# A change to a kernel

A Trainium2 kernel in raw Bass. Each change is traced through the code before it is run; then its result is given, and at the end why.

## The inputs

The reference program's inputs, by name, type and shape:

~~~text
L0_attn_x: float32 [8, 512, 256]
L0_attn_Wq: float32 [256, 256]
L0_attn_Wk: float32 [256, 256]
L0_attn_Wv: float32 [256, 256]
L0_attn_Wo: float32 [256, 256]
L0_ffn_wq_gate: int32 [704, 256]
L0_ffn_s_gate: float32 [704]
L0_ffn_wq_up: int32 [704, 256]
L0_ffn_s_up: float32 [704]
L0_ffn_wq_down: int32 [256, 704]
L0_ffn_s_down: float32 [256]
L1_attn_ln_w: float32 [256]
L1_attn_ln_b: float32 [256]
L1_attn_W_in: float32 [256, 1288]
L1_attn_dt_bias: float32 [8]
L1_attn_A_log: float32 [8]
L1_attn_D: float32 [8]
L1_attn_norm_w: float32 [512]
L1_attn_W_out: float32 [512, 256]
L1_attn_fc1_w: float32 [256, 1024]
L1_attn_fc1_b: float32 [1024]
L1_attn_fc2_w: float32 [1024, 256]
L1_attn_fc2_b: float32 [256]
L1_ffn_gate_w: float32 [704, 256]
L1_ffn_up_w: float32 [704, 256]
L1_ffn_down_w: float32 [256, 704]
L1_ffn_gate_s: float32 [704]
L1_ffn_up_s: float32 [704]
L1_ffn_down_s: float32 [256]
~~~

## The kernel

This version passes the check below. Parts that the changes do not touch are left out, as marked.

~~~python
from contextlib import ExitStack
import numpy as np
import concourse.bass as bass
from concourse import mybir
ALU = mybir.AluOpType
ACT = mybir.ActivationFunctionType
F32 = mybir.dt.float32
F16 = mybir.dt.float16
I32 = mybir.dt.int32
P = 128
NB, S, D = 8, 512, 256
KD = D // P
NT = S // P
HID = 704
NPAIR = HID // P
NMIX = NPAIR
NUP = 2 * NPAIR + 1
HALF = P // 2
DI, DXB, NH, HD = 512, 128, 8, 64
NG = 2
GH = NH // NG
INTER = 1024
KI = DI // P
KF = INTER // P
CZ, CX, CDT, CC = 0, DI, DI + 2 * DXB, DI + 2 * DXB + NH
NSMALL = 2 * DXB + NH
WIN = CC + DI
EPS = 1e-5
WS = 64.0
ZERO_POINT = 128.0
DECAY_FLOOR = -110.0
MASKED = -30000.0
SSM_DENOM = float(D) ** 0.5 / S
def at(b, per, k):
    return b * per + k
def plan(names, first):
    count, uses = [0] * 4, {}
    for i, name in enumerate(names):
        uses[name] = (first + i % 4, count[i % 4])
        count[i % 4] += 1
    return uses, {first + j: count[j] for j in range(4)}
X_USES = ([f"{w}{m}" for m in range(KD) for w in "kvq"] + [f"o{i}" for i in range(NT // 2)]
          + [f"tr{m}" for m in range(KD)] + [f"up{t}" for t in range(NUP)] + [f"dn{i}" for i in range(NT // 2)]
          + [f"hs{m}" for m in range(KD)])
SCHED = [("X", "split"), ("Z", "down"), ("X", "qkv"), ("Y", "proj"), ("Y", "gate"), ("X", "out"), ("Y", "decays"),
         ("Y", "seg", 0), ("Y", "seg", 1), ("X", "tr"), ("Y", "seg", 2), ("Y", "seg", 3), ("Y", "fc1"), ("Y", "fc2"),
         ("Y", "pairs", 0), ("X", "up", 0, 4), ("Y", "chunk", 0), ("Y", "pairs", 1), ("X", "up", 4, 6),
         ("Y", "turned", 0), ("Y", "chunk", 1), ("Y", "pairs", 2), ("X", "up", 6, 8), ("Y", "turned", 1),
         ("Y", "chunk", 2), ("Y", "pairs", 3), ("X", "up", 8, 9), ("Y", "turned", 2), ("Y", "chunk", 3),
         ("X", "up", 9, 11), ("Y", "turned", 3), ("Y", "out"), ("X", "down", 0), ("X", "down", 1), ("Y", "tr"),
         ("X", "hat"), ("Y", "up", 0, 11), ("X", "tr2")]
WEIGHT_TURN = {("Y", "proj"): ["up0"], ("Y", "seg", 0): ["dn0"], ("Y", "fc1"): ["win"], ("Y", "pairs", 1): ["fc1"],
               ("Y", "pairs", 2): ["wout"], ("Y", "pairs", 3): ["fc2"], ("Y", "out"): ["up1"], ("Y", "up", 0, 11): ["dn1"]}
Y_PARTS = {"down": lambda: [f"dn{i}" for i in range(NT // 2)],
# ... lines 55 to 61 left out
Y_USES = []
for ch, kind, *arg in [s for s in SCHED if s[0] == "Y"] + [s for s in SCHED if s[0] == "Z"]:
    Y_USES += Y_PARTS[kind](*arg)
XU, XN = plan(X_USES, 0)
YU, YN = plan(Y_USES, 4)
USES = {"X": (XU, XN), "Y": (YU, YN)}
WEIGHTS = [
# ... lines 69 to 72 left out
WIDX = {w[0]: i for i, w in enumerate(WEIGHTS)}
WIDE = ("up0", "win", "up1")
STAGE = max(k * c for n, k, c, _, _ in WEIGHTS if n in WIDE)
def same_stage_before(i):
    users = [j for j in range(i) if (WEIGHTS[j][0] in WIDE) == (WEIGHTS[i][0] in WIDE)]
    return users[-1] + 1 if users else 0
COLS = {"lnw": KD, "lnb": KD, "fc1b": KF, "normw": KI, "sup0": NUP, "sup1": NUP}
ROWS = {"dtb": NH, "alog": NH, "dskip": NH, "sdn0": D, "sdn1": D, "fc2b": D}
def build(nc, ins, out):
    with ExitStack() as ctx:
        def sb(name, shape, dt=F32):
            return ctx.enter_context(nc.sbuf_tensor(name, shape, dt))
        def sem(name):
            return ctx.enter_context(nc.semaphore(name))
        bank = [ctx.enter_context(nc.psum_tensor(f"bank{i}", [P, 512], F32)) for i in range(8)]
# ... lines 88 to 90 left out
        decay = sb("decay", [P, (NT + 1) * NH * P])
        def stage(n, k, c):
            return decay[:, 0:k * c] if n in WIDE else decay[:, STAGE:STAGE + k * c]
        col = {n: sb(f"c_{n}", [P, c]) for n, c in COLS.items()}
        row = {n: sb(f"r_{n}", [P, c]) for n, c in ROWS.items()}
        ident = sb("ident", [P, P])
        allone = sb("allone", [P, P])
        upto = sb("upto", [P, P])
        after = sb("after", [P, P])
        negid = sb("negid", [P, P], F16)
        past = sb("past", [P, GH, P], F16)
        spare = sb("spare", [P, 1])
        half = sb("half", [P, NT])
        eps, ws2_di, ws2_eps = sb("eps", [P, NT]), sb("ws2_di", [P, NT]), sb("ws2_eps", [P, NT])
        zero_point = sb("zero_point", [P, 1])
        normws = sb("normws", [P, KI])
# ... lines 107 to 115 left out
        hsh, hsl = sb("hsh", [P, KD, S], F16), sb("hsl", [P, KD, S], F16)
# ... lines 117 to 121 left out
        dtz = sb("dtz", [P, NT * NH])
        dta, dte, dtu, dtl, dtd, dtq = (sb(n, [P, NT * NH]) for n in ("dta", "dte", "dtu", "dtl", "dtd", "dtq"))
        dt = sb("dt", [P, NT, NH])
        aexp = sb("aexp", [P, NT, NH])
        decs = sb("decs", [P, 3, NT, NH])
        E = decay[:, 0:NT * NH * P].rearrange("p (c h t) -> p c h t", c=NT, h=NH)
        R = decay[:, NT * NH * P:(NT + 1) * NH * P].rearrange("p (h t) -> p h t", h=NH)
        xdt = sb("xdt", [P, 2, NH, HD])
        xw = sb("xw", [P, NH, HD])
        st = sb("st", [P, NG, GH, HD])
        yy = sb("yy", [P, 2, DI])
        sq = sb("sq", [P, DI], F16)
        ss = sb("ss", [P, NT])
# ... lines 135 to 138 left out
        F = {}
# ... lines 140 to 148 left out
        hat = F["X"]["xa"]
# ... lines 150 to 152 left out
        w_hi, w_lo = sem("w_hi"), sem("w_lo")
        consts, masks, aneg_done, normws_done, zp_done = (
            sem(n) for n in ("consts", "masks", "aneg_done", "normws_done", "zp_done"))
        xt_in, xn_in, stored = sem("xt_in"), sem("xn_in"), sem("stored")
        xh_done, xl_done, k_done, kv_done, cum_done, vh_done, vhh_done, vhl_done = (
            sem(n) for n in ("xh_done", "xl_done", "k_done", "kv_done", "cum_done", "vh_done", "vhh_done", "vhl_done"))
        C = {ch: {n: sem(f"{n}_{ch}") for n in (
            "part", "r", "stats", "mv", "ve", "rs", "xa", "th", "tl", "sg", "h", "hh", "hl")} for ch in "XY"}
        (rx2_done, vx_done, vxe_done, vy_done, hsc_done, twice_done, hat_done, x2_done, x2b_done, hs_done, hsh_done,
         hsl_done, bT_done, cT_done, xbn_done, dtz_done, z_done, absz_done, e_done, u_done, l_done, dt_step, dt_done,
         dta_done, a_done, decs_done, R_done, E_done, W_done, xdt_done, xw_done, st_step, st_done, dx_done, yi_done,
         yb_done, y_done, yg_done, ss_done, rms_step, rms_done, ygh_done, ygl_done, gl_done, glh_done, gll_done,
         m_done, yhalf_done, yout_done) = (sem(n) for n in (
             "rx2_done vx_done vxe_done vy_done hsc_done twice_done hat_done x2_done x2b_done hs_done hsh_done "
             "hsl_done bT_done cT_done xbn_done dtz_done z_done absz_done e_done u_done l_done dt_step dt_done "
             "dta_done a_done decs_done R_done E_done W_done xdt_done xw_done st_step st_done dx_done yi_done "
             "yb_done y_done yg_done ss_done rms_step rms_done ygh_done ygl_done gl_done glh_done gll_done "
             "m_done yhalf_done yout_done").split())
        RN = {"X": NT, "Y": NT}
        release = {"X": {}, "Y": {}}
        for m in range(KD):
            release["X"].update({f"k{m}": (k_done, KD, m + 1), f"v{m}": (kv_done, KD, m + 1),
# ... lines 175 to 198 left out
        def wait_before(eng, signal, b, per, k):
            if not isinstance(b, int) or b:
                eng.wait_ge(signal, at(b, per, k - per))
        def filled(eng, ch, name, b):
            k, n = USES[ch][0][name]
            eng.wait_ge(full[k], at(b, USES[ch][1][k], n + 1))
            return bank[k]
        def use(ch, name):
            return USES[ch][0][name][0]
        def per_engine(eng, phases):
            def turn(bx, by, bz):
                for step in SCHED:
                    ch, kind, *arg = step
                    b = {"X": bx, "Y": by, "Z": bz}[ch]
                    if b is not None and (ch, kind) in phases:
                        phases[ch, kind](b, *arg)
                    if isinstance(bx, int) and bx == 0 and "weight" in phases:
                        for name in WEIGHT_TURN.get(step, []):
                            phases["weight"](name)
            turn(0, None, None)
            turn(1, 0, None)
            with eng.Fori(2, NB) as i:
                turn(i, i - 1, i - 2)
            turn(None, NB - 1, NB - 2)
            turn(None, None, NB - 1)
        block = ctx.enter_context(nc.Block())
        @block.sync
        def _(sp):
            def load_x(b):
                wait_before(sp, xl_done, b, 1, 1)
                sp.dma_start(xt[:], ins["xt"][bass.ds(b, 1)].rearrange("o (k p) s -> (o p) k s", p=P)).then_inc(xt_in, 16)
                wait_before(sp, C["X"]["r"], b, RN["X"], NT // 2)
                sp.dma_start(xn[:], ins["x"][bass.ds(b, 1)].rearrange("o (i p) d -> (o p) i d", p=P)).then_inc(xn_in, 16)
            def store(b):
                sp.wait_ge(yout_done, b + 1)
                sp.dma_start(out[bass.ds(b, 1)].rearrange("o (i p) d -> (o p) i d", p=P), yout[:]).then_inc(stored, 16)
            load_x(0)
            for i, (n, k, c, integer, _) in enumerate(WEIGHTS):
                if same_stage_before(i):
                    sp.wait_ge(w_lo, same_stage_before(i))
                dst = stage(n, k, c)
                sp.dma_start(dst.bitcast(I32) if integer else dst, ins[n]).then_inc(w_in[n not in WIDE], 16)
                if n == "up0":
                    for m in COLS:
                        sp.dma_start(col[m][:], ins[m]).then_inc(rows_in, 16)
                    for m in ROWS:
                        sp.dma_start(row[m][:], ins[m].partition_broadcast(P)).then_inc(rows_in, 16)
                if n == "win":
                    load_x(1)
            load_x(2)
            with sp.Fori(3, NB) as b:
                load_x(b)
                store(b - 3)
            for b in range(NB - 3, NB):
                store(b)
            sp.wait_ge(stored, 16 * NB + 1)
        @block.tensor
        def _(pe):
            def fill(ch, name, b):
                k, n = USES[ch][0][name]
                before = [u for u in USES[ch][0] if USES[ch][0][u] == (k, (n - 1) % USES[ch][1][k])][0]
                signal, per, which = release[ch][before]
                if n:
                    pe.wait_ge(signal, at(b, per, which))
                else:
                    wait_before(pe, signal, b, per, which)
                return bank[k]
            def three(dst, lh, ll, rh, rl, first=True, last=True, shared=False):
                nc.tensor.matmul(dst, lh, rh, start=first, stop=False, skip_group_check=shared)
                nc.tensor.matmul(dst, lh, rl, start=False, stop=False, skip_group_check=shared)
                return nc.tensor.matmul(dst, ll, rh, start=False, stop=last, skip_group_check=shared)
            def product(dst, lh, ll, rh, rl, tiles):
                for n, k in enumerate(tiles):
                    last = three(dst, lh(k), ll(k), rh(k), rl(k), n == 0, n == len(tiles) - 1)
                return last
            def chan_tile(dst, w, c0, act_h, act_l, m=P):
                return product(dst, lambda k: hi[w][:, k, c0:c0 + m], lambda k: lo[w][:, k, c0:c0 + m],
                               lambda k: act_h[:, k, :], lambda k: act_l[:, k, :], range(KD))
            def tok_tile(dst, i, act_h, act_l, w, c0, n, tiles):
                return product(dst, lambda k: act_h[:, k, i * P:(i + 1) * P], lambda k: act_l[:, k, i * P:(i + 1) * P],
                               lambda k: hi[w][:, k, c0:c0 + n], lambda k: lo[w][:, k, c0:c0 + n], tiles)
            def transposes(ch, b, names, src):
                for m in range(KD):
                    dst = fill(ch, names[m], b)
                    for i in range(NT):
                        last = nc.tensor.transpose(dst[:, i * P:(i + 1) * P], src[:, i, m * P:(m + 1) * P], ident[:])
                    last.then_inc(full[use(ch, names[m])], 1)
# ... lines 286 to 300 left out
            def attn_out(b):
                if isinstance(b, int) and b == 0:
                    pe.wait_ge(w_lo, WIDX["wo"] + 1)
                for i in range(NT // 2):
                    dst = fill("X", f"o{i}", b)
                    rows_of_two(dst, i, vhh, vhl, "wo", KD, lambda k: pe.wait_ge(vhl_done, at(b, KD, k + 1))
                                ).then_inc(full[use("X", f"o{i}")], 1)
            def x_tr(b):
                pe.wait_ge(C["X"]["xa"], at(b, 1, 1))
                transposes("X", b, ["tr0", "tr1"], F["X"]["xa"])
            def up(ch, w):
                def go(b, a, e):
                    if isinstance(b, int) and b == 0:
                        pe.wait_ge(w_lo, WIDX[w] + 1)
                    pe.wait_ge(C[ch]["tl"], at(b, KD, KD))
                    for t in range(a, e):
                        dst = fill(ch, f"up{t}", b)
                        chan_tile(dst[:], w, t * P, F[ch]["th"], F[ch]["tl"]).then_inc(full[use(ch, f"up{t}")], 1)
                return go
            def down(ch, w, b, i):
                if isinstance(b, int) and b == 0:
                    pe.wait_ge(w_lo, WIDX[w] + 1)
                dst = fill(ch, f"dn{i}", b)
                rows_of_two(dst, i, F[ch]["hh"], F[ch]["hl"], w, NPAIR + 1,
                            lambda k: pe.wait_ge(C[ch]["hl"], at(b, NPAIR + 1, k + 1))).then_inc(
                    full[use(ch, f"dn{i}")], 1)
            def x_down(b, i):
                down("X", "dn0", b, i)
            def z_down(b):
                for i in range(NT // 2):
                    down("Y", "dn1", b, i)
            def x_tr2(b):
                pe.wait_ge(hat_done, at(b, 1, 1))
                transposes("X", b, ["hs0", "hs1"], hat)
            def proj(b):
                if isinstance(b, int) and b == 0:
                    pe.wait_ge(w_lo, len(WEIGHTS))
                pe.wait_ge(hsl_done, at(b, KD, KD))
                dst = fill("Y", "bt", b)
                chan_tile(dst[:], "win", CX + DXB, hsh, hsl).then_inc(full[use("Y", "bt")], 1)
                for j in range(GH):
                    dst = fill("Y", f"ct{j}", b)
                    chan_tile(dst[:], "win", CC + j * P, hsh, hsl).then_inc(full[use("Y", f"ct{j}")], 1)
                for i in range(NT):
                    dst = fill("Y", f"sm{i}", b)
                    tok_tile(dst[:, 0:NSMALL], i, hsh, hsl, "win", CX, NSMALL, range(KD)).then_inc(
                        full[use("Y", f"sm{i}")], 1)
            def decays(b):
                dst = fill("Y", "cum", b)
                pe.wait_ge(a_done, at(b, 1, 1))
                av = aexp[:].rearrange("p c h -> p (c h)")
                nc.tensor.matmul(dst[:, 0:NT * NH], upto[:], av, start=True, stop=True)
                nc.tensor.matmul(dst[:, NT * NH:2 * NT * NH], allone[:], av, start=True, stop=True)
                nc.tensor.matmul(dst[:, 2 * NT * NH:3 * NT * NH], after[:], av, start=True, stop=True).then_inc(
                    full[use("Y", "cum")], 1)
            def gate(b):
                for i in range(NT):
                    dst = fill("Y", f"z{i}", b)
                    tok_tile(dst[:], i, hsh, hsl, "win", CZ, DI, range(KD)).then_inc(full[use("Y", f"z{i}")], 1)
            def seg(b, c):
                for g in range(NG):
                    dst = fill("Y", f"seg{c}_{g}", b)
                    if g == 0:
                        pe.wait_ge(R_done, at(b, NT, c + 1))
                    nc.tensor.matmul(dst[:], after[:], R[:, g * GH:(g + 1) * GH, :], start=True, stop=False)
                    nc.tensor.matmul(dst[:], negid[:], past[:], start=False, stop=True).then_inc(
                        full[use("Y", f"seg{c}_{g}")], 1)
            def pairs(b, c):
                tok_part = slice(c * P, (c + 1) * P)
                for g in range(NG):
                    dst = fill("Y", f"g{c}_{g}", b)
                    if g == 0:
                        pe.wait_ge(cT_done, at(b, GH, GH))
                        pe.wait_ge(bT_done, at(b, 1, 1))
                    part = slice(g * HD, (g + 1) * HD)
                    nc.tensor.matmul(dst[:], bT[part, tok_part], cT[part, :, tok_part], start=True, stop=True).then_inc(
                        full[use("Y", f"g{c}_{g}")], 1)
            def chunk(b, c):
                tok_part = slice(c * P, (c + 1) * P)
                dst = fill("Y", f"yi{c}", b)
                pe.wait_ge(xdt_done, at(b, NT, c + 1))
                pe.wait_ge(W_done, at(b, NT * NG, (c + 1) * NG))
                for h in range(NH):
                    last = nc.tensor.matmul(dst[:, h * HD:(h + 1) * HD], E[:, c, h, :], xdt[:, c % 2, h, :],
                                            start=True, stop=True)
                last.then_inc(full[use("Y", f"yi{c}")], 1)
                if c < NT - 1:
                    dst = fill("Y", f"ds{c}", b)
                    pe.wait_ge(xw_done, at(b, NT - 1, c + 1))
                    pe.wait_ge(xbn_done, at(b, NT, c + 1))
                    nc.tensor.matmul(dst[:], xbn[:, c, DXB:2 * DXB], xw[:].rearrange("p h d -> p (h d)"),
                                     start=True, stop=True).then_inc(full[use("Y", f"ds{c}")], 1)
                if c:
                    dst = fill("Y", f"yx{c}", b)
                    pe.wait_ge(st_done, at(b, NT - 1, c))
                    d4 = dst[:].rearrange("p (g j d) -> p g j d", g=NG, j=GH)
                    for j in range(GH):
                        last = nc.tensor.matmul(d4[:, :, j, :], cT[:, j, tok_part], st[:, :, j, :],
                                                start=True, stop=True)
                    last.then_inc(full[use("Y", f"yx{c}")], 1)
            def turned(b, c):
                dst = fill("Y", f"ty{c}", b)
                pe.wait_ge(yg_done, at(b, NT, c + 1))
                for k in range(KI):
                    last = nc.tensor.transpose(dst[:, k * P:(k + 1) * P], yy[:, c % 2, k * P:(k + 1) * P], ident[:])
                last.then_inc(full[use("Y", f"ty{c}")], 1)
            def fc1(b):
                for t in range(KF):
                    dst = fill("Y", f"f{t}", b)
                    chan_tile(dst[:], "fc1", t * P, hsh, hsl).then_inc(full[use("Y", f"f{t}")], 1)
            def fc2(b):
                for i in range(NT // 2):
                    dst = fill("Y", f"m{i}", b)
                    rows_of_two(dst, i, glh, gll, "fc2", KF, lambda k: pe.wait_ge(gll_done, at(b, KF, k + 1))
                                ).then_inc(full[use("Y", f"m{i}")], 1)
            def y_out(b):
                for i in range(NT):
                    dst = fill("Y", f"o{i // 2}", b) if i % 2 == 0 else dst
                    pe.wait_ge(ygl_done, at(b, NT, i + 1))
                    last = tok_tile(dst[:, i % 2 * D:(i % 2 + 1) * D], i, ygh, ygl, "wout", 0, D, range(KI))
                    if i % 2:
                        last.then_inc(full[use("Y", f"o{i // 2}")], 1)
            def y_tr(b):
                pe.wait_ge(C["Y"]["xa"], at(b, 1, 1))
                transposes("Y", b, ["tq0", "tq1"], F["Y"]["xa"])
            pe.wait_ge(masks, 5)
            pe.wait_ge(w_lo, WIDX["wqkv"] + 1)
            per_engine(pe, {
                ("X", "qkv"): qkv, ("X", "out"): attn_out, ("X", "tr"): x_tr, ("X", "up"): up("X", "up0"),
                ("X", "down"): x_down, ("X", "tr2"): x_tr2, ("Y", "proj"): proj, ("Y", "gate"): gate,
                ("Y", "decays"): decays, ("Y", "seg"): seg, ("Y", "pairs"): pairs, ("Y", "chunk"): chunk,
                ("Y", "turned"): turned, ("Y", "fc1"): fc1, ("Y", "fc2"): fc2, ("Y", "out"): y_out,
                ("Y", "tr"): y_tr, ("Y", "up"): up("Y", "up1"), ("Z", "down"): z_down})
        @block.scalar
        def _(act):
            def weight(name):
                i = WIDX[name]
                n, k, c, integer, scale = WEIGHTS[i]
                act.wait_ge(w_in[n not in WIDE], 16 * sum((w[0] in WIDE) == (n in WIDE) for w in WEIGHTS[:i + 1]))
                src, dst = stage(n, k, c), hi[n][:].rearrange("p k c -> p (k c)")
                if n == "wout":
# ... lines 442 to 450 left out
                last.then_inc(w_hi, 1)
            def split(b):
                act.wait_ge(xt_in, at(b, 16, 16))
                nc.scalar.copy(xh[:], xt[:]).then_inc(xh_done, 1)
            def qkv(b):
                for m in range(KD):
                    src = filled(act, "X", f"k{m}", b)
# ... lines 458 to 461 left out
            def split_tr(ch, names):
                def go(b):
                    for m in range(KD):
                        src = filled(act, ch, names[m], b)
                        nc.scalar.copy(F[ch]["th"][:, m, :], src[:]).then_inc(C[ch]["th"], 1)
                return go
            def up(ch, scales):
                def go(b, a, e):
                    f = F[ch]
                    for t in range(a, e):
                        p0, p1 = (0, P) if t < 2 * NPAIR else (HALF, P)
                        pair = t // 2 if t < 2 * NPAIR else NPAIR
                        if t % 2 == 0:
                            src = filled(act, ch, f"up{t}", b)
                            if pair:
                                act.wait_ge(C[ch]["h"], at(b, NPAIR + 1, pair))
                            if t < 2 * NPAIR:
                                nc.scalar.activation(f["sg"][:], src[:], ACT.Silu,
                                                     scale=col[scales][:, t:t + 1]).then_inc(C[ch]["sg"], 1)
                            else:
                                nc.scalar.activation(f["sg"][HALF:P, :], src[0:HALF, :], ACT.Silu,
                                                     scale=col[scales][0:HALF, t:t + 1]).then_inc(C[ch]["sg"], 1)
                        if t % 2 or t == 2 * NPAIR:
                            act.wait_ge(C[ch]["h"], at(b, NPAIR + 1, pair + 1))
                            nc.scalar.copy(f["hh"][p0:P, pair, :], f["h32"][p0:P, pair % 2, :]).then_inc(C[ch]["hh"], 1)
                return go
            def x_tr2(b):
                for m in range(KD):
                    src = filled(act, "X", f"hs{m}", b)
                    nc.scalar.activation(hs32[:, m, :], src[:], ACT.Identity, bias=col["lnb"][:, m:m + 1],
                                         scale=col["lnw"][:, m:m + 1]).then_inc(hs_done, 1)
            def proj(b):
                src = filled(act, "Y", "bt", b)
                nc.scalar.activation(bT[:], src[:], ACT.Copy, scale=1 / WS).then_inc(bT_done, 1)
                for j in range(GH):
                    src = filled(act, "Y", f"ct{j}", b)
                    nc.scalar.activation(cT[:, j, :], src[:], ACT.Copy, scale=1 / WS).then_inc(cT_done, 1)
                for i in range(NT):
                    src = filled(act, "Y", f"sm{i}", b)
                    nc.scalar.activation(xbn[:, i, :], src[:, 0:2 * DXB], ACT.Copy, scale=1 / WS).then_inc(xbn_done, 1)
                act.preload_act_table_set("natural_log_exp_and_others")
                act.wait_ge(absz_done, at(b, 1, 1))
                nc.scalar.activation(dte[:], dta[:], ACT.Exp, scale=-1.0).then_inc(e_done, 1)
                act.wait_ge(u_done, at(b, 1, 1))
                nc.scalar.activation(dtl[:], dtu[:], ACT.Ln).then_inc(l_done, 1)
            def decays(b):
                src = filled(act, "Y", "cum", b)
                nc.scalar.activation(decs[:].rearrange("p w c h -> p (w c h)"), src[:, 0:3 * NT * NH], ACT.Exp).then_inc(
                    decs_done, 1)
            def gate(b):
                for i in range(NT):
                    src = filled(act, "Y", f"z{i}", b)
                    nc.scalar.activation(zs[:, i, :], src[:], ACT.Silu, scale=1 / WS).then_inc(z_done, 1)
            def seg(b, c):
                for g in range(NG):
                    src = filled(act, "Y", f"seg{c}_{g}", b)
                    nc.scalar.activation(E[:, c, g * GH:(g + 1) * GH, :].rearrange("p h t -> p (h t)"), src[:],
                                         ACT.Exp).then_inc(E_done, 1)
# ... lines 520 to 546 left out
        def _(dve):
# ... lines 548 to 571 left out
            def low(out, src, high):
                return v.tensor_tensor(out, src, high, ALU.subtract)
# ... lines 574 to 589 left out
            def split(b):
                dve.wait_ge(xh_done, at(b, 1, 1))
                low(xl[:], xt[:], xh[:]).then_inc(xl_done, 1)
# ... lines 593 to 618 left out
            def split_tr(ch, names):
                def go(b):
                    for m in range(KD):
                        dve.wait_ge(C[ch]["th"], at(b, KD, m + 1))
                        low(F[ch]["tl"][:, m, :], bank[use(ch, names[m])][:], F[ch]["th"][:, m, :]).then_inc(
                            C[ch]["tl"], 1)
                return go
            def up(ch, scales):
                def go(b, a, e):
                    f = F[ch]
                    for t in range(a, e):
                        if t % 2 == 0 and t < 2 * NPAIR:
                            continue
                        pair = t // 2
                        p0 = 0 if t < 2 * NPAIR else HALF
                        src = filled(dve, ch, f"up{t}", b)
                        dve.wait_ge(C[ch]["sg"], at(b, NPAIR + 1, pair + 1))
                        if pair >= 2:
                            dve.wait_ge(C[ch]["hl"], at(b, NPAIR + 1, pair - 1))
                        v.scalar_tensor_tensor(out=f["h32"][p0:P, pair % 2, :], in0=src[p0:P, :],
                                               scalar=col[scales][p0:P, t:t + 1], in1=f["sg"][p0:P, :],
                                               op0=ALU.mult, op1=ALU.mult).then_inc(C[ch]["h"], 1)
                return go
# ... lines 642 to 650 left out
            def x_down(b, i):
                down("X", "sdn0", b, i)
                if i:
                    norm_stats("X", b, 1)
# ... lines 655 to 661 left out
            def x_hat(b):
                dve.wait_ge(hsc_done, at(b, 1, 1))
                normed("X", hat, hsc, hat_done)
                dve.wait_ge(twice_done, at(b, 1, 1))
                normed("X", x2, twice, x2_done)
# ... lines 667 to 672 left out
            def proj(b):
                for i in range(NT):
                    src = filled(dve, "Y", f"sm{i}", b)
                    dve.wait_ge(xbn_done, at(b, NT, i + 1))
                    v.scalar_tensor_tensor(out=dtz[:, i * NH:(i + 1) * NH], in0=src[:, 2 * DXB:NSMALL], scalar=1 / WS,
                                           in1=row["dtb"][:], op0=ALU.mult, op1=ALU.add).then_inc(dtz_done, 1)
                dve.wait_ge(dtz_done, at(b, NT, NT))
                v.scalar_tensor_tensor(out=dta[:], in0=dtz[:], scalar=-1.0, in1=dtz[:], op0=ALU.mult,
                                       op1=ALU.max).then_inc(absz_done, 1)
                dve.wait_ge(e_done, at(b, 1, 1))
                v.tensor_scalar(dtu[:], dte[:], 1.0, None, ALU.add).then_inc(u_done, 1)
                dve.wait_ge(u_done, at(b, 1, 1))
                v.tensor_scalar(dtd[:], dtu[:], -1.0, None, ALU.add).then_inc(dt_step, 1)
                dve.wait_ge(dt_step, at(b, 9, 1))
                v.tensor_scalar(dtq[:], dtd[:], -0.5, 1.0, ALU.mult, ALU.add).then_inc(dt_step, 1)
                dve.wait_ge(dt_step, at(b, 9, 2))
                v.tensor_tensor(dtq[:], dtq[:], dtd[:], ALU.mult).then_inc(dt_step, 1)
                dve.wait_ge(dt_step, at(b, 9, 3))
                dve.wait_ge(l_done, at(b, 1, 1))
                v.tensor_tensor(dtq[:], dtq[:], dtl[:], ALU.max).then_inc(dt_step, 1)
                dve.wait_ge(dt_step, at(b, 9, 4))
                v.tensor_tensor(dtq[:], dtq[:], dtd[:], ALU.min).then_inc(dt_step, 1)
                dve.wait_ge(dt_step, at(b, 9, 5))
                v.tensor_scalar(dtd[:], dtd[:], 1e-30, None, ALU.add).then_inc(dt_step, 1)
                dve.wait_ge(dt_step, at(b, 9, 6))
                v.reciprocal(dtd[:], dtd[:]).then_inc(dt_step, 1)
                dve.wait_ge(dt_step, at(b, 9, 7))
                v.scalar_tensor_tensor(out=dtq[:], in0=dtq[:], scalar=1e-30, in1=dtd[:], op0=ALU.add,
                                       op1=ALU.mult).then_inc(dt_step, 1)
                dve.wait_ge(dt_step, at(b, 9, 8))
                v.tensor_tensor(dtq[:], dtq[:], dte[:], ALU.mult).then_inc(dt_step, 1)
                dve.wait_ge(dt_step, at(b, 9, 9))
                v.scalar_tensor_tensor(out=dt[:].rearrange("p c h -> p (c h)"), in0=dtz[:], scalar=0.0, in1=dtq[:],
                                       op0=ALU.max, op1=ALU.add).then_inc(dt_done, 1)
                dve.wait_ge(dt_done, at(b, 1, 1))
                v.tensor_tensor(dta[:].rearrange("p (c h) -> p c h", c=NT), dt[:],
                                aneg[:].unsqueeze(1).to_broadcast([P, NT, NH]), ALU.mult).then_inc(dta_done, 1)
                dve.wait_ge(dta_done, at(b, 1, 1))
                v.tensor_scalar(aexp[:].rearrange("p c h -> p (c h)"), dta[:], DECAY_FLOOR, None, ALU.max).then_inc(
                    a_done, 1)
            def pairs(b, c):
                for g in range(NG):
                    src = filled(dve, "Y", f"g{c}_{g}", b)
                    dve.wait_ge(E_done, at(b, NT * NG, c * NG + g + 1))
                    w = E[:, c, g * GH:(g + 1) * GH, :].rearrange("p h t -> p (h t)")
                    v.tensor_tensor(w, src[:], w, ALU.mult).then_inc(W_done, 1)
            def chunk(b, c):
                if c < NT - 1:
                    dve.wait_ge(decs_done, at(b, 1, 1))
                    src = filled(dve, "Y", f"ds{c}", b)
                    for g in range(NG):
                        part = slice(g * HD, (g + 1) * HD)
                        own = src[part, g * GH * HD:(g + 1) * GH * HD].rearrange("p (j d) -> p j d", j=GH)
                        if c == 0:
                            last = v.tensor_copy(st[part, g, :, :], own)
                        else:
                            filled(dve, "Y", f"yx{c}", b)
                            dve.wait_ge(st_done, at(b, NT - 1, c))
                            v.tensor_tensor(st[part, g, :, :], st[part, g, :, :],
                                            decs[part, 1, c, g * GH:(g + 1) * GH].unsqueeze(2).to_broadcast([HD, GH, HD]),
                                            ALU.mult).then_inc(st_step, 1)
                            dve.wait_ge(st_step, at(b, (NT - 2) * NG, (c - 1) * NG + g + 1))
                            last = v.tensor_tensor(st[part, g, :, :], st[part, g, :, :], own, ALU.add)
                    last.then_inc(st_done, 1)
                y = yy[:, c % 2, :]
                src = filled(dve, "Y", f"yi{c}", b)
                dve.wait_ge(dx_done, at(b, NT, c + 1))
                v.tensor_tensor(y, src[:], y, ALU.add).then_inc(yi_done, 1)
                if c:
                    src = filled(dve, "Y", f"yx{c}", b)
                    s3 = src[:].rearrange("p (h d) -> p h d", h=NH)
                    v.tensor_tensor(s3, s3, decs[:, 0, c, :].unsqueeze(2).to_broadcast([P, NH, HD]),
                                    ALU.mult).then_inc(yb_done, 1)
                    dve.wait_ge(yb_done, at(b, NT - 1, c))
                    dve.wait_ge(yi_done, at(b, NT, c + 1))
                    v.tensor_tensor(y, src[:], y, ALU.add).then_inc(y_done, 1)
                    dve.wait_ge(y_done, at(b, NT - 1, c))
                dve.wait_ge(yi_done, at(b, NT, c + 1))
                dve.wait_ge(z_done, at(b, NT, c + 1))
                v.tensor_tensor(y, y, zs[:, c, :], ALU.mult).then_inc(yg_done, 1)
            def turned(b, c):
                dve.wait_ge(ygh_done, at(b, NT, c + 1))
                tok_part = slice(c * P, (c + 1) * P)
                low(ygl[:, :, tok_part], bank[use("Y", f"ty{c}")][:].rearrange("p (k t) -> p k t", k=KI),
                    ygh[:, :, tok_part]).then_inc(ygl_done, 1)
            def fc1(b):
                for t in range(KF):
                    dve.wait_ge(gl_done, at(b, KF, t + 1))
                    v.tensor_copy(glh[:, t, :], gl32[:, t % 2, :]).then_inc(glh_done, 1)
            def fc2(b):
                dve.wait_ge(x2b_done, at(b, 1, 1))
                for i in range(NT // 2):
# ... lines 765 to 783 left out
            weight("wo")
            dve.wait_ge(rows_in, 16 * (len(COLS) + len(ROWS)))
            v.tensor_scalar(normws[:], col["normw"][:], WS, None, ALU.mult).then_inc(normws_done, 1)
            dve.wait_ge(aneg_done, 1)
            v.tensor_scalar(aneg[:], aneg[:], -1.0, None, ALU.mult).then_inc(aneg_done, 1)
            per_engine(dve, {
                "weight": weight, ("X", "split"): lambda b: None if isinstance(b, int) and b == 0 else split(b),
                ("X", "qkv"): qkv, ("X", "out"): attn_out, ("X", "tr"): split_tr("X", ["tr0", "tr1"]),
                ("X", "up"): up("X", "sup0"), ("X", "down"): x_down, ("X", "hat"): x_hat, ("X", "tr2"): x_tr2,
                ("Y", "proj"): proj, ("Y", "pairs"): pairs, ("Y", "chunk"): chunk, ("Y", "turned"): turned,
                ("Y", "fc1"): fc1, ("Y", "fc2"): fc2, ("Y", "out"): y_out, ("Y", "tr"): split_tr("Y", ["tq0", "tq1"]),
                ("Y", "up"): up("Y", "sup1"), ("Z", "down"): z_down})
        @block.gpsimd
        def _(pool):
            g = nc.gpsimd
            for tile, value in ((ident, 0.0), (upto, 1.0), (after, 1.0), (negid, 0.0), (past, 1.0)):
                g.memset(tile[:], value).then_inc(consts, 1)
            pool.wait_ge(consts, 11)
            g.affine_select(out=ident[:], in_=ident[:], pattern=[[-1, P]], compare_op=ALU.not_equal, fill=1.0, base=0,
                            channel_multiplier=1).then_inc(masks, 1)
            g.affine_select(out=upto[:], in_=upto[:], pattern=[[1, P]], compare_op=ALU.is_ge, fill=0.0, base=0,
                            channel_multiplier=-1).then_inc(masks, 1)
            g.affine_select(out=after[:], in_=after[:], pattern=[[-1, P]], compare_op=ALU.is_gt, fill=0.0, base=0,
                            channel_multiplier=1).then_inc(masks, 1)
            g.affine_select(out=negid[:], in_=negid[:], pattern=[[-1, P]], compare_op=ALU.not_equal, fill=MASKED,
                            base=0, channel_multiplier=1).then_inc(masks, 1)
            g.affine_select(out=past[:], in_=past[:], pattern=[[0, GH], [-1, P]], compare_op=ALU.is_gt, fill=0.0,
                            base=0, channel_multiplier=1).then_inc(masks, 1)
            pool.wait_ge(masks, 5)
            pool.wait_ge(rows_in, 16 * (len(COLS) + len(ROWS)))
            def inv_root(ch, b, turn):
                f, c = F[ch], C[ch]
                pool.wait_ge(c["mv"], at(b, 2, turn + 1))
                g.tensor_tensor(f["ve"][:], f["mv"][:, :, 1], eps[:], ALU.add).then_inc(c["ve"], 1)
                pool.wait_ge(c["ve"], at(b, 2, turn + 1))
                g.tensor_tensor(f["rs"][:], f["ve"][:], half[:], ALU.pow).then_inc(c["rs"], 1)
            def qkv(b):
                for m in range(KD):
                    pool.wait_ge(vhh_done, at(b, KD, m + 1))
                    g.tensor_tensor(vhl[:, m, :], vh32[:, m, :], vhh[:, m, :], ALU.subtract).then_inc(vhl_done, 1)
            def up(ch):
                def go(b, a, e):
                    f = F[ch]
                    for t in range(a, e):
                        if t % 2 == 0 and t < 2 * NPAIR:
                            continue
                        pair = t // 2
                        p0 = 0 if t < 2 * NPAIR else HALF
                        pool.wait_ge(C[ch]["hh"], at(b, NPAIR + 1, pair + 1))
                        if p0:
                            pool.wait_ge(C[ch]["hl"], at(b, NPAIR + 1, pair))
                        g.tensor_tensor(f["hl"][p0:P, pair, :], f["h32"][p0:P, pair % 2, :], f["hh"][p0:P, pair, :],
                                        ALU.subtract).then_inc(C[ch]["hl"], 1)
                        if p0:
                            pool.wait_ge(C[ch]["hl"], at(b, NPAIR + 1, pair + 1))
                return go
            def x_down(b, i):
                if i == 0:
                    return
# ... lines 843 to 854 left out
                g.tensor_tensor(hsc[:], f["rs"][:], vy[:], ALU.mult).then_inc(hsc_done, 1)
            def x_hat(b):
                pool.wait_ge(x2_done, at(b, 1, 1))
                g.tensor_tensor(x2[:], x2[:], row["fc2b"][:].unsqueeze(1).to_broadcast([P, NT, D]), ALU.add).then_inc(
                    x2b_done, 1)
            def seg(b, c):
                pool.wait_ge(a_done, at(b, 1, 1))
                if c:
                    filled(pool, "Y", f"seg{c - 1}_{NG - 1}", b)
                g.tensor_tensor(R, aexp[:, c, :].unsqueeze(2).to_broadcast([P, NH, P]),
                                upto[:].unsqueeze(1).to_broadcast([P, NH, P]), ALU.mult).then_inc(R_done, 1)
            def chunk(b, c):
                x3 = xbn[:, c, 0:DXB].rearrange("p (g o d) -> p g o d", g=NG, o=1).to_broadcast([P, NG, GH, HD])
                if c == 0:
                    pool.wait_ge(xbn_done, at(b, NT, NT))
                    pool.wait_ge(dt_done, at(b, 1, 1))
                if c >= 2:
                    filled(pool, "Y", f"yi{c - 2}", b)
                    pool.wait_ge(xw_done, at(b, NT - 1, c - 1))
                g.tensor_tensor(xdt[:, c % 2].rearrange("p (g j) d -> p g j d", g=NG), x3,
                                dt[:, c, :].rearrange("p (g j o) -> p g j o", g=NG, o=1).to_broadcast([P, NG, GH, HD]),
                                ALU.mult).then_inc(xdt_done, 1)
                if c >= 2:
                    filled(pool, "Y", f"ty{c - 2}", b)
                    pool.wait_ge(ss_done, at(b, NT, c - 1))
                g.tensor_tensor(yy[:, c % 2, :].rearrange("p (g j d) -> p g j d", g=NG, j=GH), x3,
                                row["dskip"][:].rearrange("p (g j o) -> p g j o", g=NG, o=1).to_broadcast(
                                    [P, NG, GH, HD]), ALU.mult).then_inc(dx_done, 1)
                if c < NT - 1:
                    if c:
                        filled(pool, "Y", f"ds{c - 1}", b)
                    pool.wait_ge(xdt_done, at(b, NT, c + 1))
                    pool.wait_ge(decs_done, at(b, 1, 1))
                    g.tensor_tensor(xw[:], xdt[:, c % 2], decs[:, 2, c, :].unsqueeze(2).to_broadcast([P, NH, HD]),
                                    ALU.mult).then_inc(xw_done, 1)
            def turned(b, c):
                if c < NT - 1:
                    return
# ... lines 893 to 897 left out
                g.tensor_tensor(rms[:], rms[:], half[:], ALU.pow).then_inc(rms_done, 1)
            def fc1(b):
                for t in range(KF):
                    pool.wait_ge(glh_done, at(b, KF, t + 1))
                    g.tensor_tensor(gll[:, t, :], gl32[:, t % 2, :], glh[:, t, :], ALU.subtract).then_inc(gll_done, 1)
            per_engine(pool, {
                ("X", "qkv"): qkv, ("X", "out"): lambda b: inv_root("X", b, 0), ("X", "up"): up("X"),
                ("X", "down"): x_down, ("X", "hat"): x_hat, ("Y", "seg"): seg, ("Y", "chunk"): chunk,
                ("Y", "turned"): turned, ("Y", "fc1"): fc1, ("Y", "out"): lambda b: inv_root("Y", b, 0),
                ("Y", "up"): up("Y"), ("Z", "down"): lambda b: inv_root("Y", b, 1)})
def ktiles(w):
    k, c = w.shape
    if k % P:
        w = np.concatenate([w[:k // P * P], np.zeros((P - k % P, c), w.dtype), w[k // P * P:]])
    return np.ascontiguousarray(w.reshape(-1, P, c).transpose(1, 0, 2)).reshape(P, -1)
def up_order(gate, up):
    parts = []
    for t in range(NPAIR):
        parts += [gate[t * P:(t + 1) * P], up[t * P:(t + 1) * P]]
    return np.concatenate(parts + [gate[NPAIR * P:], up[NPAIR * P:]])
def columns(v):
    return np.ascontiguousarray(v.reshape(-1, P).T)
def kernel(**inputs):
# ... lines 921 to 941 left out
    ins = {n: nc.dram_tensor(f"in_{n}", v.shape, mybir.dt.from_np(v.dtype), kind="ExternalInput").ap()
           for n, v in arrays.items()}
    out = nc.dram_tensor("out", (NB, S, D), F32, kind="ExternalOutput").ap()
# ... lines 945 to 948 left out
~~~

## The check

Each version is built for the chip and then run in the instruction-level simulator with its race detector on. The run must end, and the outputs must be finite and agree with the reference within bounds. A version can fail by a data race, a semaphore race, a deadlock, NaN or inf, wrong values, a read of memory that it has not written, or a refusal by the build. The simulator fills memory that was never written with NaN and refuses most reads of bytes that still belong to an earlier tile.

## Change 1, to the kernel above

~~~diff
--- before.py
+++ after.py
@@ -42,8 +42,8 @@
 X_USES = ([f"{w}{m}" for m in range(KD) for w in "kvq"] + [f"o{i}" for i in range(NT // 2)]
           + [f"tr{m}" for m in range(KD)] + [f"up{t}" for t in range(NUP)] + [f"dn{i}" for i in range(NT // 2)]
           + [f"hs{m}" for m in range(KD)])
-SCHED = [("X", "split"), ("Z", "down"), ("X", "qkv"), ("Y", "proj"), ("Y", "gate"), ("X", "out"), ("Y", "decays"),
-         ("Y", "seg", 0), ("Y", "seg", 1), ("X", "tr"), ("Y", "seg", 2), ("Y", "seg", 3), ("Y", "fc1"), ("Y", "fc2"),
+SCHED = [("X", "split"), ("Z", "down"), ("Y", "gate"), ("Y", "proj"), ("X", "qkv"), ("Y", "decays"), ("Y", "seg", 0),
+         ("Y", "seg", 1), ("X", "out"), ("Y", "seg", 2), ("Y", "seg", 3), ("Y", "fc1"), ("X", "tr"), ("Y", "fc2"),
          ("Y", "pairs", 0), ("X", "up", 0, 4), ("Y", "chunk", 0), ("Y", "pairs", 1), ("X", "up", 4, 6),
          ("Y", "turned", 0), ("Y", "chunk", 1), ("Y", "pairs", 2), ("X", "up", 6, 8), ("Y", "turned", 1),
          ("Y", "chunk", 2), ("Y", "pairs", 3), ("X", "up", 8, 9), ("Y", "turned", 2), ("Y", "chunk", 3),
@@ -97,6 +97,7 @@
         allone = sb("allone", [P, P])
         upto = sb("upto", [P, P])
         after = sb("after", [P, P])
+        upto16, after16 = sb("upto16", [P, P], F16), sb("after16", [P, P], F16)
         negid = sb("negid", [P, P], F16)
         past = sb("past", [P, GH, P], F16)
         spare = sb("spare", [P, 1])
@@ -125,7 +126,9 @@
         aexp = sb("aexp", [P, NT, NH])
         decs = sb("decs", [P, 3, NT, NH])
         E = decay[:, 0:NT * NH * P].rearrange("p (c h t) -> p c h t", c=NT, h=NH)
-        R = decay[:, NT * NH * P:(NT + 1) * NH * P].rearrange("p (h t) -> p h t", h=NH)
+        Rh, Rl = (decay[:, (2 * NT + i) * NH * P // 2:(2 * NT + i + 1) * NH * P // 2].bitcast(F16).rearrange(
+            "p (h t) -> p h t", h=NH) for i in range(2))
+        ah, al = sb("ah", [P, NT, NH], F16), sb("al", [P, NT, NH], F16)
         xdt = sb("xdt", [P, 2, NH, HD])
         xw = sb("xw", [P, NH, HD])
         st = sb("st", [P, NG, GH, HD])
@@ -160,12 +163,12 @@
             "part", "r", "stats", "mv", "ve", "rs", "xa", "th", "tl", "sg", "h", "hh", "hl")} for ch in "XY"}
         (rx2_done, vx_done, vxe_done, vy_done, hsc_done, twice_done, hat_done, x2_done, x2b_done, hs_done, hsh_done,
          hsl_done, bT_done, cT_done, xbn_done, dtz_done, z_done, absz_done, e_done, u_done, l_done, dt_step, dt_done,
-         dta_done, a_done, decs_done, R_done, E_done, W_done, xdt_done, xw_done, st_step, st_done, dx_done, yi_done,
+         dta_done, a_done, ah_done, al_done, decs_done, Rh_done, Rl_done, E_done, W_done, xdt_done, xw_done, st_step, st_done, dx_done, yi_done,
          yb_done, y_done, yg_done, ss_done, rms_step, rms_done, ygh_done, ygl_done, gl_done, glh_done, gll_done,
          m_done, yhalf_done, yout_done) = (sem(n) for n in (
              "rx2_done vx_done vxe_done vy_done hsc_done twice_done hat_done x2_done x2b_done hs_done hsh_done "
              "hsl_done bT_done cT_done xbn_done dtz_done z_done absz_done e_done u_done l_done dt_step dt_done "
-             "dta_done a_done decs_done R_done E_done W_done xdt_done xw_done st_step st_done dx_done yi_done "
+             "dta_done a_done ah_done al_done decs_done Rh_done Rl_done E_done W_done xdt_done xw_done st_step st_done dx_done yi_done "
              "yb_done y_done yg_done ss_done rms_step rms_done ygh_done ygl_done gl_done glh_done gll_done "
              "m_done yhalf_done yout_done").split())
         RN = {"X": NT, "Y": NT}
@@ -333,9 +336,6 @@
                 pe.wait_ge(hat_done, at(b, 1, 1))
                 transposes("X", b, ["hs0", "hs1"], hat)
             def proj(b):
-                if isinstance(b, int) and b == 0:
-                    pe.wait_ge(w_lo, len(WEIGHTS))
-                pe.wait_ge(hsl_done, at(b, KD, KD))
                 dst = fill("Y", "bt", b)
                 chan_tile(dst[:], "win", CX + DXB, hsh, hsl).then_inc(full[use("Y", "bt")], 1)
                 for j in range(GH):
@@ -354,15 +354,20 @@
                 nc.tensor.matmul(dst[:, 2 * NT * NH:3 * NT * NH], after[:], av, start=True, stop=True).then_inc(
                     full[use("Y", "cum")], 1)
             def gate(b):
+                if isinstance(b, int) and b == 0:
+                    pe.wait_ge(w_lo, len(WEIGHTS))
+                pe.wait_ge(hsl_done, at(b, KD, KD))
                 for i in range(NT):
                     dst = fill("Y", f"z{i}", b)
                     tok_tile(dst[:], i, hsh, hsl, "win", CZ, DI, range(KD)).then_inc(full[use("Y", f"z{i}")], 1)
             def seg(b, c):
                 for g in range(NG):
                     dst = fill("Y", f"seg{c}_{g}", b)
-                    if g == 0:
-                        pe.wait_ge(R_done, at(b, NT, c + 1))
-                    nc.tensor.matmul(dst[:], after[:], R[:, g * GH:(g + 1) * GH, :], start=True, stop=False)
+                    group = slice(g * GH, (g + 1) * GH)
+                    pe.wait_ge(Rh_done, at(b, NT * NG, c * NG + g + 1))
+                    nc.tensor.matmul(dst[:], after16[:], Rh[:, group, :], start=True, stop=False)
+                    pe.wait_ge(Rl_done, at(b, NT * NG, c * NG + g + 1))
+                    nc.tensor.matmul(dst[:], after16[:], Rl[:, group, :], start=False, stop=False)
                     nc.tensor.matmul(dst[:], negid[:], past[:], start=False, stop=True).then_inc(
                         full[use("Y", f"seg{c}_{g}")], 1)
             def pairs(b, c):
@@ -423,7 +428,7 @@
             def y_tr(b):
                 pe.wait_ge(C["Y"]["xa"], at(b, 1, 1))
                 transposes("Y", b, ["tq0", "tq1"], F["Y"]["xa"])
-            pe.wait_ge(masks, 5)
+            pe.wait_ge(masks, 7)
             pe.wait_ge(w_lo, WIDX["wqkv"] + 1)
             per_engine(pe, {
                 ("X", "qkv"): qkv, ("X", "out"): attn_out, ("X", "tr"): x_tr, ("X", "up"): up("X", "up0"),
@@ -710,6 +715,20 @@
                 dve.wait_ge(dta_done, at(b, 1, 1))
                 v.tensor_scalar(aexp[:].rearrange("p c h -> p (c h)"), dta[:], DECAY_FLOOR, None, ALU.max).then_inc(
                     a_done, 1)
+                dve.wait_ge(a_done, at(b, 1, 1))
+                v.tensor_copy(ah[:], aexp[:]).then_inc(ah_done, 1)
+                dve.wait_ge(ah_done, at(b, 1, 1))
+                low(al[:], aexp[:], ah[:]).then_inc(al_done, 1)
+            def seg(b, c):
+                for n in range(NG):
+                    group = slice(n * GH, (n + 1) * GH)
+                    if c:
+                        filled(dve, "Y", f"seg{c - 1}_{n}", b)
+                    else:
+                        dve.wait_ge(al_done, at(b, 1, 1))
+                        dve.wait_ge(masks, 7)
+                    v.tensor_tensor(Rl[:, group, :], al[:, c, group].unsqueeze(2).to_broadcast([P, GH, P]),
+                                    upto16[:].unsqueeze(1).to_broadcast([P, GH, P]), ALU.mult).then_inc(Rl_done, 1)
             def pairs(b, c):
                 for g in range(NG):
                     src = filled(dve, "Y", f"g{c}_{g}", b)
@@ -790,26 +809,29 @@
                 "weight": weight, ("X", "split"): lambda b: None if isinstance(b, int) and b == 0 else split(b),
                 ("X", "qkv"): qkv, ("X", "out"): attn_out, ("X", "tr"): split_tr("X", ["tr0", "tr1"]),
                 ("X", "up"): up("X", "sup0"), ("X", "down"): x_down, ("X", "hat"): x_hat, ("X", "tr2"): x_tr2,
-                ("Y", "proj"): proj, ("Y", "pairs"): pairs, ("Y", "chunk"): chunk, ("Y", "turned"): turned,
+                ("Y", "proj"): proj, ("Y", "seg"): seg, ("Y", "pairs"): pairs, ("Y", "chunk"): chunk, ("Y", "turned"): turned,
                 ("Y", "fc1"): fc1, ("Y", "fc2"): fc2, ("Y", "out"): y_out, ("Y", "tr"): split_tr("Y", ["tq0", "tq1"]),
                 ("Y", "up"): up("Y", "sup1"), ("Z", "down"): z_down})
         @block.gpsimd
         def _(pool):
             g = nc.gpsimd
-            for tile, value in ((ident, 0.0), (upto, 1.0), (after, 1.0), (negid, 0.0), (past, 1.0)):
+            for tile, value in ((ident, 0.0), (upto, 1.0), (after, 1.0), (upto16, 1.0), (after16, 1.0), (negid, 0.0),
+                                (past, 1.0)):
                 g.memset(tile[:], value).then_inc(consts, 1)
-            pool.wait_ge(consts, 11)
+            pool.wait_ge(consts, 13)
             g.affine_select(out=ident[:], in_=ident[:], pattern=[[-1, P]], compare_op=ALU.not_equal, fill=1.0, base=0,
                             channel_multiplier=1).then_inc(masks, 1)
-            g.affine_select(out=upto[:], in_=upto[:], pattern=[[1, P]], compare_op=ALU.is_ge, fill=0.0, base=0,
-                            channel_multiplier=-1).then_inc(masks, 1)
-            g.affine_select(out=after[:], in_=after[:], pattern=[[-1, P]], compare_op=ALU.is_gt, fill=0.0, base=0,
-                            channel_multiplier=1).then_inc(masks, 1)
+            for tile in (upto, upto16):
+                g.affine_select(out=tile[:], in_=tile[:], pattern=[[1, P]], compare_op=ALU.is_ge, fill=0.0, base=0,
+                                channel_multiplier=-1).then_inc(masks, 1)
+            for tile in (after, after16):
+                g.affine_select(out=tile[:], in_=tile[:], pattern=[[-1, P]], compare_op=ALU.is_gt, fill=0.0, base=0,
+                                channel_multiplier=1).then_inc(masks, 1)
             g.affine_select(out=negid[:], in_=negid[:], pattern=[[-1, P]], compare_op=ALU.not_equal, fill=MASKED,
                             base=0, channel_multiplier=1).then_inc(masks, 1)
             g.affine_select(out=past[:], in_=past[:], pattern=[[0, GH], [-1, P]], compare_op=ALU.is_gt, fill=0.0,
                             base=0, channel_multiplier=1).then_inc(masks, 1)
-            pool.wait_ge(masks, 5)
+            pool.wait_ge(masks, 7)
             pool.wait_ge(rows_in, 16 * (len(COLS) + len(ROWS)))
             def inv_root(ch, b, turn):
                 f, c = F[ch], C[ch]
@@ -858,12 +880,15 @@
                 g.tensor_tensor(x2[:], x2[:], row["fc2b"][:].unsqueeze(1).to_broadcast([P, NT, D]), ALU.add).then_inc(
                     x2b_done, 1)
             def seg(b, c):
-                pool.wait_ge(a_done, at(b, 1, 1))
-                if c:
-                    filled(pool, "Y", f"seg{c - 1}_{NG - 1}", b)
-                g.tensor_tensor(R, aexp[:, c, :].unsqueeze(2).to_broadcast([P, NH, P]),
-                                upto[:].unsqueeze(1).to_broadcast([P, NH, P]), ALU.mult).then_inc(R_done, 1)
-            def chunk(b, c):
+                for n in range(NG):
+                    group = slice(n * GH, (n + 1) * GH)
+                    if c:
+                        filled(pool, "Y", f"seg{c - 1}_{n}", b)
+                    else:
+                        pool.wait_ge(ah_done, at(b, 1, 1))
+                    g.tensor_tensor(Rh[:, group, :], ah[:, c, group].unsqueeze(2).to_broadcast([P, GH, P]),
+                                    upto16[:].unsqueeze(1).to_broadcast([P, GH, P]), ALU.mult).then_inc(Rh_done, 1)
+            def pairs(b, c):
                 x3 = xbn[:, c, 0:DXB].rearrange("p (g o d) -> p g o d", g=NG, o=1).to_broadcast([P, NG, GH, HD])
                 if c == 0:
                     pool.wait_ge(xbn_done, at(b, NT, NT))
@@ -902,7 +927,7 @@
                     g.tensor_tensor(gll[:, t, :], gl32[:, t % 2, :], glh[:, t, :], ALU.subtract).then_inc(gll_done, 1)
             per_engine(pool, {
                 ("X", "qkv"): qkv, ("X", "out"): lambda b: inv_root("X", b, 0), ("X", "up"): up("X"),
-                ("X", "down"): x_down, ("X", "hat"): x_hat, ("Y", "seg"): seg, ("Y", "chunk"): chunk,
+                ("X", "down"): x_down, ("X", "hat"): x_hat, ("Y", "seg"): seg, ("Y", "pairs"): pairs,
                 ("Y", "turned"): turned, ("Y", "fc1"): fc1, ("Y", "out"): lambda b: inv_root("Y", b, 0),
                 ("Y", "up"): up("Y"), ("Z", "down"): lambda b: inv_root("Y", b, 1)})
 def ktiles(w):
~~~

### Trace

1. The hunks in order. `SCHED`: gate moves before proj, X qkv after proj, X out after seg 1, X tr after fc1; `Y_USES` follows. New SBUF: `upto16`, `after16`, `ah`, `al`. `R` becomes F16 `Rh`, `Rl` in `decay`. Semaphores: `ah_done`, `al_done`, `Rh_done`, `Rl_done` replace `R_done`. PE: two waits move from proj to gate; seg gets three F16 matmuls; masks 5 becomes 7. DVE: `ah`, `al`, and a seg phase writing `Rl`. Pool: two more memsets and selects; seg writes `Rh` per group; the chunk body becomes `pairs`.

2. Do `Rh` and `Rl` overlap each other or E? NT*NH*P is 4096 float32 columns, so E is 0:4096. For i=0 the slice is 8*1024//2 = 4096 to 9*1024//2 = 4608; for i=1 it is 4608 to 5120. Each holds 512 float32, which is 1024 F16 = 8*128. They are disjoint, inside the old `R` range. The added SBUF is 256+256+64+64 bytes per partition; the total cannot be formed.

3. Do the semaphore names line up? The tuple has `a_done, ah_done, al_done, decs_done, Rh_done, Rl_done`; the string has the same sequence. No printed line still names `R_done`.

4. Constants. Five pool memsets with a threshold of 11 imply six increments elsewhere, in unprinted code. Seven memsets make 13. The selects number ident, upto, upto16, after, after16, negid, past: seven, matching `pool.wait_ge(masks, 7)` and the PE wait. DVE reads `upto16` behind `dve.wait_ge(masks, 7)`. Both F16 tiles get memset before select. The float32 `upto` and `after` still feed `decays`.

5. Are the `ah` and `al` chains safe on DVE, where the Trainium skill says same-engine read-after-write is not safe by program order? `dve.wait_ge(a_done, at(b, 1, 1))` precedes the copy, `dve.wait_ge(ah_done, ...)` precedes `low(al...)`, and DVE seg at c=0 waits `al_done`. Pool waits `ah_done` at c=0. All reads have waits.

6. Counts for `Rh_done`: at b=0, c=0, g=0 the PE waits 1; c=0, g=1 waits 2; c=2, g=1 waits 6; c=3, g=1 waits 8. Each b adds 4*2 = 8. At b=1, c=0, g=0 the wait is 9. `Rl_done` counts the same, each having a single incrementing engine.

7. Can `Rl` be overwritten while PE reads it? For c=1, n=0 DVE waits `filled(dve, "Y", "seg0_0", b)`; that increment sits on the third matmul, after the `Rl` read, and TensorE matmuls complete in program order. Pool does likewise for `Rh`. For c=0 of the next b, DVE has passed `E_done` for all eight segs of the former b in `pairs`, which ACT sets after `filled`. Pool inherits that through `ah_done(b)`. `ah` itself was last read by pool seg(b-1,3): its `Rh_done` reached PE, then ACT, then DVE through `E_done`. That closes too.

8. Does seg lock up? DVE seg(1) needs seg0 full; PE seg(0) needs only the `Rh`, `Rl` issued for c=0 and freed banks. X out now stands between seg 1 and seg 2 on PE, DVE and pool: PE `attn_out` needs `vhl_done` from pool qkv, which precedes seg. Pool `inv_root("X", b, 0)` waits on `mv`, whose producer is probably DVE after PE out; parts of that are unprinted. No printed wait there points at a later step.

9. PSUM banks. The first 13 Y uses were bt, ct0-3, sm0-3, z0-3; now z0-3 on 4,5,6,7, bt on 4, ct on 5,6,7,4, sm on 5,6,7,4, then cum on 5 as before. Later banks do not shift. cum now follows sm0 in bank 5; seg0_0 follows sm1, seg0_1 follows sm2, seg1_0 follows sm3. `fill` finds the predecessor by name, and sm was already followed by z0 under its release entry, unprinted. DVE `dtz` comes after `xbn_done`, and PE decays waits `a_done`, behind all four dtz, so both readers have finished by then. z0-z3 now meet the former b's last uses through `wait_before`, as the first four uses did; Z down stands ahead of gate.

10. Gate before proj: does ACT overwrite `zs` while DVE chunk(b-1) reads it? Formerly ACT had met `absz_done(b)` before gate. Now ACT waits `full` for z0, which PE raises after turned(b-1,3). That had `pe.wait_ge(yg_done, at(b, NT, c + 1))`, and `yg_done` is on the reading instruction. The order holds without the old wait.

11. The moved waits. `pe.wait_ge(w_lo, len(WEIGHTS))` and `hsl_done` are in gate, which comes first on PE; proj and fc1 inherit them by PE order. "win" and `hsl` are therefore ready.

12. Weight loading in turn 0. "up0" is keyed to proj, now before X qkv; "dn0" to seg 0, before X out. Relative weight order stays. SP after "win" runs `load_x(1)`, waiting `xl_done` >= 1 and X `r` >= 4+2-4 = 2, produced by X out. X out still precedes fc1, where win converts, and the weights behind `load_x(1)` convert at pairs 1 and later. The win DMA needs up0's `w_lo`, available earlier. No cycle appears; `weight` is partly unprinted.

13. Pool `pairs`: does it wait on later steps? c=0 needs `xbn_done`, `dt_done`, `decs_done`: proj and decays, earlier. c=1 needs ds0 from chunk 0, listed before pairs 1. c=2 needs yi0, ty0, ds1 and `ss_done` 1: chunk 0, turned 0 and chunk 1 precede pairs 2. c=3 needs yi1, ty1 and `ss_done` 2: turned 1 precedes pairs 3. The writer of `ss_done` is unprinted, but must serve chunk or turned of c-2.

14. Early pool writes at c=0: `yy[:, 0]` was read by turned(b-1,2) and, for `ss`, by unprinted code. `xbn_done(b)` follows sm fills, behind PE's turned and chunk of b-1. `xdt` and `xw` were last read by the same PE chunks. At c=1 the buffers `xdt[:, 1]` and `yy[:, 1]` belong to chunk(b-1,3), likewise past; `xw` has the ds0 wait.

15. Operands and values. F16 stationary with F16 moving, shapes [128,128] and [128,4,128] into 512 columns; `start` only on the first matmul, `stop` on the third. Broadcast products by 0 or 1 are exact. `ah` plus `al` keeps about 22 bits, with a floor near 6e-8 for small values; summed over 128 the exponent error stays around 1e-5 or less. -110 and -30000 fit F16. DVE's and pool's inputs all start at partition 0, and neither new op touches PSUM.

16. ACT tables: gate's Silu now precedes the exp/ln preload in proj, and Exp in decays follows qkv. Silu and Exp already alternated around one preload; table insertion for the rest is unprinted builder work.

17. Weighing: no printed place fails. The riskiest new access is ACT's earlier write of `zs`, closed by `pe.wait_ge(yg_done, at(b, NT, c + 1))` in turned. Remaining doubt lies in unprinted shared buffers and the space total. The forecast is a pass.

Verdict before the run: it passes the check (chance of passing: 83 in 100).

### Result

The version passed the check.

## Why change 1 passed

A near version read memory that it had not written, or went out of bounds:

~~~text
RuntimeError: Attempt to read data for sbuf tensor hsh (id: 64) accessed memory that's uninitialized
~~~

From that version to this one:

~~~diff
--- before.py
+++ after.py
@@ -337,7 +337,4 @@
                 transposes("X", b, ["hs0", "hs1"], hat)
             def proj(b):
-                if isinstance(b, int) and b == 0:
-                    pe.wait_ge(w_lo, len(WEIGHTS))
-                pe.wait_ge(hsl_done, at(b, KD, KD))
                 dst = fill("Y", "bt", b)
                 chan_tile(dst[:], "win", CX + DXB, hsh, hsl).then_inc(full[use("Y", "bt")], 1)
@@ -358,4 +355,7 @@
                     full[use("Y", "cum")], 1)
             def gate(b):
+                if isinstance(b, int) and b == 0:
+                    pe.wait_ge(w_lo, len(WEIGHTS))
+                pe.wait_ge(hsl_done, at(b, KD, KD))
                 for i in range(NT):
                     dst = fill("Y", f"z{i}", b)
~~~

The reorder in `SCHED` puts `("Y", "gate")` ahead of `("Y", "proj")`, so on TensorE the first reader of `hsh` and `hsl` in a turn is now `gate`'s `tok_tile(dst[:], i, hsh, hsl, "win", CZ, DI, range(KD))`. What keeps it right is `pe.wait_ge(hsl_done, at(b, KD, KD))`, now at the head of `gate`: for b=0 it demands 2, for b=1 it demands 4. The weight wait `pe.wait_ge(w_lo, len(WEIGHTS))` moved with it. `proj` and `fc1`, which also read `hsh` and `hsl`, come later on the same engine and inherit both.

The near version differs only in leaving these three lines in `proj`. There `gate`'s matmuls run with no wait on `hsl_done`, and the message reports the result: a read of `sbuf tensor hsh` that is `uninitialized`. The read named is very likely the z0 matmul in `gate`, since the message does not give the instruction.

The rule comes from the code and from the Trainium skill's architecture overview: engines run in parallel and meet only at semaphores, so on its own engine a wait protects only what is issued after it. When phases swap, the wait has to stand before the new first reader, unless an earlier wait already covers it.

On a chip. No chip run of this version is shown, and a pass in the simulator leaves that open.

The trace in hindsight. The forecast was right. Step 11 decided it: the moved waits stand in `gate`, "which comes first on PE". The numbers recount: `Rh_done` rises 8 per batch, seven selects give 7, and 11 plus two memsets gives 13. The run settles the open doubts on SBUF space, the `zs` overwrite and the new bank order for this check. Steps 4, 8, 9, 12, 13, 14 and 16 leaned partly on left-out lines. Step 17 ranked `zs` as the riskiest access, while the near version broke at `hsh`, which step 11 had closed.

To carry over. When a schedule change swaps two phases on one engine, find the new first reader of each shared buffer and check that the waits for its data and weights moved to that phase, or that an earlier wait already covers them.
